# A change to a kernel

A Trainium2 kernel in Tile for eight cores. Each change is traced through the code before it is run; then its result is given, and at the end why.

## The inputs

From the reference program:

~~~python
kernel_name = 'mk_vit_tower_postln_d1_tok_img512_r4_aa7d07'
~~~

The reference program's inputs, by name, type and shape, before any split over the cores:

~~~text
x: bfloat16 [8, 32, 32, 29]
L0_tok_W: bfloat16 [29, 128]
L0_attn_Wl: bfloat16 [16, 128, 128]
L0_attn_bl: bfloat16 [16, 128]
L0_attn_Wq: bfloat16 [16, 128, 32]
L0_attn_Wk: bfloat16 [16, 128, 32]
L0_attn_Wv: bfloat16 [16, 128, 32]
L0_attn_Wo: bfloat16 [128, 512]
L0_attn_bo: bfloat16 [128]
L0_ffn_Wq: bfloat16 [128, 1024]
L0_ffn_bq: bfloat16 [1024]
L0_ffn_keys: bfloat16 [8, 2, 64, 64]
L0_ffn_w_down: bfloat16 [4096, 128]
L0_ffn_w_up: bfloat16 [4096, 128]
~~~

## The kernel

This version passes the check below.

~~~python
import heapq
import itertools
import math
import numpy as np
import concourse.bass as bass
from concourse import mybir
from concourse.masks import make_identity
from concourse.kernels.custom_comms.mesh import tile_mesh_allgather_device
BF = mybir.dt.bfloat16
F16 = mybir.dt.float16
F32 = mybir.dt.float32
AL = mybir.AluOpType
ACTF = mybir.ActivationFunctionType
AX = mybir.AxisListType
NB = 8
SHIFT = 25.0
def input_shard_spec():
    return {"x": (("core_a", "core_b", "hbm"), None, None, None)}
def _pe_table():
    pos = np.arange(2048, dtype=np.float32)[:, None]
    div = np.exp(np.arange(0, 128, 2, dtype=np.float32) * (-math.log(10000.0) / 128))
    pe = np.zeros((2048, 128), np.float32)
    pe[:, 0::2] = np.sin(pos * div)
    pe[:, 1::2] = np.cos(pos * div)
    return np.ascontiguousarray(pe[:1024])
def kernel(tc, ins, outs):
    nc = tc.nc
    out = outs[0]
    pe_d = nc.inline_tensor(_pe_table(), name="pe_table")
    with tc.tile_pool(name="const", bufs=1) as cp, \
         tc.tile_pool(name="attn", bufs=2) as ap, \
         tc.tile_pool(name="psS", bufs=2, space=bass.MemoryType.PSUM) as psS, \
         tc.tile_pool(name="psO", bufs=1, space=bass.MemoryType.PSUM) as psO:
      fin = cp.tile([128, NB, 128], BF, name="fin")
      KT = cp.tile([128, 4, 1024], F16, name="KT")
      V = cp.tile([128, NB, 16, 33], F16, name="V")
      Qbd = [cp.tile([128, 4, 4, 128], F16, name=f"Qbd{i}") for i in range(2)]
      rall = cp.tile([128, NB, 16], F32, name="rall")
      cand = [cp.tile([128, 8, 4, 8], F32, name=f"cand{i}") for i in range(2)]
      wdT = cp.tile([128, 32, 128], BF, name="wdT")
      BTbd = cp.tile([128, 4, 32, 64], BF, name="BTbd")
      PS = {}
      def mps(name):
          pool, tag = PS["pool"]
          return pool.tile([128, 512], F32, name=name, tag=tag)
      with tc.tile_pool(name="pro", bufs=1) as pro, \
           tc.tile_pool(name="psP", bufs=5, space=bass.MemoryType.PSUM) as psP:
        PS["pool"] = (psP, "p")
        x_sb = pro.tile([128, NB, 29], BF, name="x_sb")
        nc.sync.dma_start(out=x_sb[:], in_=ins["x"].rearrange("b h w f -> (b h w) f").rearrange("(k p) f -> p k f", p=128))
        W_sb = pro.tile([29, 128], BF, name="W_sb")
        nc.scalar.dma_start(out=W_sb[:], in_=ins["L0_tok_W"][:, :])
        pe_sb = pro.tile([128, NB, 128], F32, name="pe_sb")
        pe_r = pe_d[:, :].rearrange("(k p) d -> p k d", p=128)
        nc.scalar.dma_start(out=pe_sb[:, 0:2], in_=pe_r[:, 0:2])
        Wl_sb = pro.tile([128, 16, 128], BF, name="Wl_sb")
        wqkv_sb = pro.tile([128, 16, 3, 32], BF, name="wqkv_sb")
        Wl_r = ins["L0_attn_Wl"].rearrange("h o i -> o h i")
        nc.sync.dma_start(out=Wl_sb[:, 0:8, :], in_=Wl_r[:, 0:8, :])
        for i, nm in enumerate(("Wq", "Wk", "Wv")):
            (nc.scalar, nc.sync, nc.scalar)[i].dma_start(out=wqkv_sb[:, :, i, :], in_=ins["L0_attn_" + nm].rearrange("h i d -> i h d"))
        nc.sync.dma_start(out=Wl_sb[:, 8:16, :], in_=Wl_r[:, 8:16, :])
        bl_sb = pro.tile([16, 128], BF, name="bl_sb")
        nc.sync.dma_start(out=bl_sb[:], in_=ins["L0_attn_bl"][:, :])
        nc.scalar.dma_start(out=pe_sb[:, 2:8], in_=pe_r[:, 2:8])
        Wo_sb = pro.tile([128, 512], BF, name="Wo_sb")
        nc.sync.dma_start(out=Wo_sb[:], in_=ins["L0_attn_Wo"][:, :])
        bo_sb = pro.tile([1, 128], BF, name="bo_sb")
        nc.sync.dma_start(out=bo_sb[:], in_=ins["L0_attn_bo"].rearrange("(o m) -> o m", o=1))
        Wq2_sb = pro.tile([128, 1024], BF, name="Wq2_sb")
        nc.sync.dma_start(out=Wq2_sb[:], in_=ins["L0_ffn_Wq"][:, :])
        bq_sb = pro.tile([8, 128], BF, name="bq_sb")
        nc.sync.dma_start(out=bq_sb[:], in_=ins["L0_ffn_bq"].rearrange("(h x) -> h x", h=8))
        keys_sb = pro.tile([64, 8, 2, 64], BF, name="keys_sb")
        nc.sync.dma_start(out=keys_sb[:], in_=ins["L0_ffn_keys"].rearrange("h p n c -> n h p c"))
        wd_sb = pro.tile([128, 32, 128], BF, name="wd_sb")
        wu_sb = cp.tile([128, 32, 128], BF, name="wu_sb")
        for nm, t in (("w_down", wd_sb), ("w_up", wu_sb)):
            v = ins["L0_ffn_" + nm].rearrange("(i jh j) d -> jh i j d", i=64, jh=2)
            for jh in range(2):
                nc.sync.dma_start(out=t[64 * jh:64 * jh + 64, :, :], in_=v[jh])
        idb = cp.tile([128, 128], BF, name="idb")
        make_identity(nc, idb[:])
        idh = cp.tile([128, 128], F16, name="idh")
        nc.vector.tensor_copy(out=idh[:], in_=idb[:])
        ones = cp.tile([1, 128], F16, name="ones")
        nc.vector.memset(ones[:], 1.0)
        cmask = cp.tile([128, 4, 128], F16, name="cmask")
        nc.gpsimd.memset(cmask[:], 0.0)
        nc.gpsimd.affine_select(out=cmask[:], in_=cmask[:], pattern=[[0, 4], [1, 128]], compare_op=AL.is_ge, fill=-60000.0, base=0, channel_multiplier=-1)
        epsb = cp.tile([128, 1], F32, name="epsb")
        nc.vector.memset(epsb[:], 1e-5)
        nshift = cp.tile([128, 1], F32, name="nshift")
        nc.vector.memset(nshift[:], -SHIFT)
        nc.scalar.preload_act_table_set("natural_log_exp_and_others")
        for q in Qbd:
            nc.gpsimd.memset(q[:].rearrange("p a b c -> p (a b c)").bitcast(F32), 0.0)
        nc.gpsimd.memset(V[:, :, :, 32:33], 1.0)
        for c in cand:
            nc.gpsimd.memset(c[:], -3.0e38)
        xT = pro.tile([29, NB, 128], BF, name="xT")
        pxt = mps("pxt")
        pxtv = pxt[:].bitcast(BF).rearrange("p (k t) -> p k t", k=NB)
        for k in range(NB):
            nc.tensor.transpose(pxtv[0:29, k, :], x_sb[:, k, :], idb[:])
        nc.vector.tensor_copy(out=xT[:], in_=pxtv[0:29])
        h0 = cp.tile([128, NB, 128], F32, name="h0")
        h0h = pro.tile([128, NB, 128], F16, name="h0h")
        h0T = cp.tile([128, NB, 128], F16, name="h0T")
        pht = mps("pht")
        phtv = pht[:].bitcast(F16).rearrange("p (k t) -> p k t", k=NB)
        def embed(a, b):
            n = b - a
            pe_ps = mps("pemb")
            pv = pe_ps[:, 0:128 * n].rearrange("p (k d) -> p k d", k=n)
            for k in range(n):
                nc.tensor.matmul(pv[:, k, :], lhsT=xT[:, a + k, :], rhs=W_sb[:], start=True, stop=True)
            nc.vector.tensor_tensor(out=h0[:, a:b, :], in0=pv, in1=pe_sb[:, a:b, :], op=AL.add)
            nc.scalar.copy(out=h0h[:, a:b, :], in_=h0[:, a:b, :])
            for k in range(a, b):
                nc.tensor.transpose(phtv[:, k, :], h0h[:, k, :], idh[:])
            nc.vector.tensor_copy(out=h0T[:, a:b], in_=phtv[:, a:b])
        embed(0, 2)
        blT = pro.tile([128, 16], BF, name="blT")
        pbl = mps("pbl")
        nc.tensor.transpose(pbl[:, 0:8].bitcast(BF), bl_sb[:], idb[0:16, 0:16])
        nc.vector.tensor_copy(out=blT[:], in_=pbl[:, 0:8].bitcast(BF))
        M_sb = cp.tile([128, 3, 16, 32], F16, name="M_sb")
        for h0_ in range(0, 16, 5):
            n = min(5, 16 - h0_)
            pf = mps("pfold")
            for k in range(n):
                h = h0_ + k
                nc.tensor.matmul(pf[:, 96 * k:96 * k + 96], lhsT=Wl_sb[:, h, :], rhs=wqkv_sb[:, h].rearrange("p a b -> p (a b)"), start=True, stop=True)
            (nc.scalar.copy if h0_ % 2 else nc.vector.tensor_copy)(out=M_sb[:, :, h0_:h0_ + n, :].rearrange("p a h d -> p h a d"),
                           in_=pf[:, 0:96 * n].rearrange("p (h a d) -> p h a d", h=n, a=3))
        bcol = cp.tile([128, 2, 4], F16, name="bcol")
        pb = mps("pbcol")
        for a, w in ((0, 0), (1, 2)):
            for h in range(16):
                r = 32 * (h % 4)
                nc.tensor.matmul(pb[r:r + 32, 4 * a + h // 4:4 * a + h // 4 + 1], lhsT=wqkv_sb[:, h, w, :], rhs=blT[:, h:h + 1], start=True, stop=True, tile_position=(0, r))
        nc.vector.tensor_copy(out=bcol[:].rearrange("p a g -> p (a g)"), in_=pb[:, 0:8])
        Mf = M_sb[:].rearrange("p a h d -> p a (h d)")
        def qkv(b):
            lx = h0T[:, b, :]
            ps = {}
            def q0():
                ps[0] = mps("pQ")
                for g in range(4):
                    nc.tensor.matmul(ps[0][:, 128 * g:128 * g + 128], lhsT=Mf[:, 0, 128 * g:128 * g + 128], rhs=lx, start=True, stop=True)
            def q1():
                QT = ap.tile([128, 4, 128], F16, name="QT", tag="QT")
                nc.vector.tensor_tensor(out=QT[:], in0=ps[0][:].rearrange("p (g s) -> p g s", g=4), in1=bcol[:, 0, :].unsqueeze(2).broadcast_to([128, 4, 128]), op=AL.add)
                for h in range(4):
                    nc.sync.dma_start(out=Qbd[b % 2][32 * h:32 * h + 32, :, h, :], in_=QT[32 * h:32 * h + 32])
            def k0():
                ps[1] = mps("pK")
                for g in range(4):
                    nc.tensor.matmul(ps[1][:, 128 * g:128 * g + 128], lhsT=Mf[:, 1, 128 * g:128 * g + 128], rhs=lx, start=True, stop=True)
            def k1():
                nc.scalar.copy(out=KT[:, :, 128 * b:128 * b + 128], in_=ps[1][:].rearrange("p (g s) -> p g s", g=4))
            def v0():
                ps[2] = mps("pV")
                nc.tensor.matmul(ps[2][:], lhsT=lx, rhs=Mf[:, 2, :], start=True, stop=True)
            def v1():
                nc.scalar.copy(out=V[:, b, :, 0:32], in_=ps[2][:].rearrange("p (h d) -> p h d", h=16))
            return [q0, q1, k0, k1, v0, v1]
        for f in qkv(0):
            f()
        embed(2, 5)
        embed(5, 8)
        for f in qkv(1):
            f()
        WoT = cp.tile([128, 4, 128], BF, name="WoT")
        pwo = mps("pwo")
        pwov = pwo[:, 0:256].bitcast(BF).rearrange("p (c m) -> p c m", c=4)
        for c in range(4):
            nc.tensor.transpose(pwov[:, c, :], Wo_sb[:, 128 * c:128 * c + 128], idb[:])
        nc.vector.tensor_copy(out=WoT[:], in_=pwov)
        pbo = mps("pbo")
        for c in range(4):
            nc.tensor.matmul(pbo[0:1, 0:128], lhsT=bcol[:, 1, c:c + 1], rhs=WoT[:, c, :], start=(c == 0), stop=False)
        nc.tensor.matmul(pbo[0:1, 0:128], lhsT=ones[:, 0:1], rhs=bo_sb[:], start=False, stop=True)
        bo2 = cp.tile([1, 128], F16, name="bo2")
        nc.vector.tensor_copy(out=bo2[:], in_=pbo[0:1, 0:128])
        WqT = pro.tile([128, 8, 128], BF, name="WqT")
        pq = mps("pwq")
        pqv = pq[:].bitcast(BF).rearrange("p (h d) -> p h d", h=8)
        for h in range(8):
            nc.tensor.transpose(pqv[:, h, :], Wq2_sb[:, 128 * h:128 * h + 128], idb[:])
        nc.scalar.copy(out=WqT[:], in_=pqv)
        keysT = pro.tile([128, 8, 2, 64], BF, name="keysT")
        nc.gpsimd.memset(keysT[:], 0.0)
        pk = mps("pkeys")
        pkv = pk[:, 0:256].bitcast(BF).rearrange("p (h n) -> p h n", h=8)
        for h in range(8):
            nc.tensor.transpose(pkv[:, h, :], keys_sb[:, h].rearrange("n p c -> n (p c)"), idb[0:64, 0:64])
        for p in range(2):
            nc.vector.tensor_copy(out=keysT[64 * p:64 * p + 64, :, p, :], in_=pkv[64 * p:64 * p + 64])
        bqT = pro.tile([128, 8], BF, name="bqT")
        pbq = mps("pbq")
        nc.tensor.transpose(pbq[:, 0:4].bitcast(BF), bq_sb[:], idb[0:8, 0:8])
        nc.vector.tensor_copy(out=bqT[:], in_=pbq[:, 0:4].bitcast(BF))
        M2 = cp.tile([128, 2, 8, 64], F16, name="M2")
        B2 = cp.tile([1, 2, 8, 64], F16, name="B2")
        for g in range(2):
            pm = mps("pm2")
            pb = mps("pb2")
            for k in range(4):
                h = 4 * g + k
                rhs = keysT[:, h].rearrange("p a n -> p (a n)")
                nc.tensor.matmul(pm[:, 128 * k:128 * k + 128], lhsT=WqT[:, h, :], rhs=rhs, start=True, stop=True)
                nc.tensor.matmul(pb[0:1, 128 * k:128 * k + 128], lhsT=bqT[:, h:h + 1], rhs=rhs, start=True, stop=True)
            nc.scalar.copy(out=M2[:, :, 4 * g:4 * g + 4, :].rearrange("p a h n -> p h a n"), in_=pm[:].rearrange("p (h a n) -> p h a n", h=4, a=2))
            nc.vector.tensor_copy(out=B2[:, :, 4 * g:4 * g + 4, :].rearrange("p a h n -> p h a n"), in_=pb[0:1].rearrange("p (h a n) -> p h a n", h=4, a=2))
        M2f = M2[:].rearrange("p a h n -> p a (h n)")
        B2f = B2[:].rearrange("p a h n -> p a (h n)")
        def wd_transposes():
            for c in range(4):
                pw = mps("pwd")
                pwv = pw[:].bitcast(BF).rearrange("p (j e) -> p j e", j=8)
                for j in range(8):
                    nc.tensor.transpose(pwv[:, j, :], wd_sb[:, 8 * c + j, :], idb[:])
                nc.vector.tensor_copy(out=wdT[:, 8 * c:8 * c + 8, :], in_=pwv)
        wd_transposes()
        nc.gpsimd.memset(BTbd[:].rearrange("p a b c -> p (a b c)").bitcast(F32), 0.0)
      with tc.tile_pool(name="work", bufs=2, reuse_waits="tile") as wp, \
           tc.tile_pool(name="psU", bufs=1, space=bass.MemoryType.PSUM, reuse_waits="tile") as psU, \
           tc.tile_pool(name="psI", bufs=3, space=bass.MemoryType.PSUM, reuse_waits="tile") as psI, \
           tc.tile_pool(name="psM", bufs=1, space=bass.MemoryType.PSUM, reuse_waits="tile") as psM:
        PS["pool"] = (psM, "m")
        hall = cp.tile([128, NB, 128], F32, name="hall")
        FS = {}
        timeline = []
        count = itertools.count()
        def at(pos, fn):
            heapq.heappush(timeline, (pos, next(count), fn))
        def ln_stats(src):
            stt = ap.tile([128, 6], F32, name="bst", tag="bst")
            nc.vector.bn_stats(out=stt[:], in_=src[:])
            mv = ap.tile([128, 2], F32, name="mv", tag="mv")
            nc.vector.bn_aggr(out=mv[:], in_=stt[:])
            return mv
        def ln_rstd(mv):
            rs = ap.tile([128, 1], F32, name="rs", tag="rs")
            nc.scalar.activation(out=rs[:], in_=mv[:, 1:2], func=ACTF.Ln, bias=epsb[:])
            nc.scalar.activation(out=rs[:], in_=rs[:], func=ACTF.Exp, scale=-0.5)
            return rs
        def ln_apply(src, mv, rs, dst):
            nc.vector.tensor_scalar(out=dst, in0=src[:], scalar1=mv[:, 0:1], scalar2=rs[:], op0=AL.subtract, op1=AL.mult)
        def attn(b):
            L = {}
            Ps = {}
            po = {}
            pss_ = {}
            def s_exp(g, tb):
                ps = psS.tile([128, 512], F32, name="ps", tag="s")
                nc.tensor.matmul(ps[:], lhsT=KT[:, g, 128 * tb:128 * tb + 128], rhs=Qbd[b % 2][:, g].rearrange("p h s -> p (h s)"), start=True, stop=(tb != b))
                if tb == b:
                    nc.tensor.matmul(ps[:], lhsT=idh[:], rhs=cmask[:].rearrange("p h s -> p (h s)"), start=False, stop=True)
                pss_[g, tb] = ps
            def s_e(g, tb):
                ps = pss_[g, tb]
                P = ap.tile([128, 4, 128], BF, name="P", tag="P", bufs=20)
                nc.scalar.activation(out=P[:], in_=ps[:].rearrange("p (h s) -> p h s", h=4), func=ACTF.Exp, bias=nshift[:])
                Ps[g, tb] = P
            def pv(g, h):
                hf = g // 2
                if g == 0 and h == 0:
                    L["On"] = ap.tile([128, 16, 32], F16, name="On", tag="On")
                if g % 2 == 0 and h == 0:
                    po[hf] = psO.tile([128, 8, 33], F32, name="po", tag="o")
                hh = 4 * g + h
                for tb in range(b + 1):
                    nc.tensor.matmul(po[hf][:, hh % 8, :], lhsT=Ps[g, tb][:, h, :], rhs=V[:, tb, hh, :], start=(tb == 0), stop=(tb == b))
            def norm(hf):
                r = rall[:, b, 8 * hf:8 * hf + 8]
                nc.vector.reciprocal(out=r, in_=po[hf][:, :, 32])
                nc.vector.tensor_tensor(out=L["On"][:, 8 * hf:8 * hf + 8, :], in0=po[hf][:, :, 0:32], in1=r.unsqueeze(2).broadcast_to([128, 8, 32]), op=AL.mult)
            n = 4 * (b + 1)
            order = list(range(b, -1, -1))
            for g in range(4):
                for k, tb in enumerate(order):
                    pos = b + (g * (b + 1) + k + 0.3) / n
                    at(pos, lambda g=g, tb=tb: s_exp(g, tb))
                    at(pos + min(0.04, 1.1 / n), lambda g=g, tb=tb: s_e(g, tb))
                for h in range(4):
                    at(b + 0.25 * (g + 1) + 0.05 + 0.045 * h, lambda g=g, h=h: pv(g, h))
                if g % 2:
                    at(b + 0.25 * (g + 1) + 0.23, lambda g=g: norm(g // 2))
            def t0():
                L["pt"] = mps("pOT")[:, 0:256].bitcast(F16).rearrange("p (c s) -> p c s", c=4)
                Onf = L["On"][:].rearrange("p h d -> p (h d)")
                for c in range(4):
                    nc.tensor.transpose(L["pt"][:, c, :], Onf[:, 128 * c:128 * c + 128], idh[:])
            def t1():
                L["OT"] = ap.tile([128, 4, 128], F16, name="OT", tag="OT", bufs=1)
                nc.scalar.copy(out=L["OT"][:], in_=L["pt"])
            def t2():
                py = L["py"] = mps("py")
                for c in range(4):
                    nc.tensor.matmul(py[:, 0:128], lhsT=L["OT"][:, c, :], rhs=WoT[:, c, :], start=(c == 0), stop=False)
                nc.tensor.matmul(py[:, 0:128], lhsT=ones[:], rhs=bo2[:], start=False, stop=True)
            def t3():
                hres = L["hres"] = ap.tile([128, 128], F32, name="hres", tag="hres")
                nc.vector.tensor_tensor(out=hres[:], in0=L["py"][:, 0:128], in1=h0[:, b, :], op=AL.add)
                L["mv"] = ln_stats(hres)
            def t4():
                L["rs"] = ln_rstd(L["mv"])
            def t5():
                ln_apply(L["hres"], L["mv"], L["rs"], hall[:, b, :])
            for pos, fn in ((1.27, t0), (1.33, t1), (1.38, t2), (1.44, t3), (1.50, t4), (1.56, t5)):
                at(b + pos, fn)
        def f1(b):
            fs = FS[b] = {"hT": wp.tile([128, 128], F16, name="hT", tag="hT", bufs=3),
                          "AT": wp.tile([128, 32, 64], BF, name="AT", tag="AT"),
                          "BT": wp.tile([128, 32, 64], BF, name="BT", tag="BT", bufs=1)}
            h = hall[:, b, :]
            s = wp.tile([128, 2, 8, 64], F32, name="s", tag="sc", bufs=1)
            sf = s[:].rearrange("p a h n -> p a (h n)")
            st = wp.tile([128, 2, 8, 8], F32, name="st", tag="st", bufs=1)
            s1t, s2t = st[:, 0], st[:, 1]
            c = cand[b % 2]
            top = wp.tile([128, 8, 8], F32, name="top", tag="top", bufs=1)
            ex = wp.tile([128, 8, 8], F32, name="ex", tag="ex", bufs=1)
            Z = wp.tile([128, 8], F32, name="Z", tag="Z", bufs=1)
            off = wp.tile([128, 2, 8], F32, name="off", tag="off", bufs=1)
            ab = wp.tile([128, 2, 8], F32, name="ab", tag="ab", bufs=1)
            ta = wp.tile([128, 8], F32, name="ta", tag="ta", bufs=1)
            thr = wp.tile([128, 2, 8, 2], F32, name="thr", tag="thr", bufs=1)
            d = wp.tile([128, 2, 8, 64], F32, name="d", tag="d", bufs=1)
            e = wp.tile([128, 2, 8, 64], BF, name="e", tag="e", bufs=1)
            A = wp.tile([128, 4, 8, 64], BF, name="A", tag="A", bufs=1)
            B = wp.tile([128, 4, 8, 64], BF, name="B", tag="B", bufs=1)
            dA = wp.tile([128, 4, 8, 64], BF, name="dA", tag="dA", bufs=1)
            dB = wp.tile([128, 4, 8, 64], BF, name="dB", tag="dB", bufs=1)
            lt = wp.tile([128, 8, 64], BF, name="lt", tag="lt", bufs=1)
            e1, e2 = e[:, 0], e[:, 1]
            def bc_s(p):
                return s[:, p].unsqueeze(1).broadcast_to([128, 2, 8, 64])
            def bc_v(v):
                return v.rearrange("p h r -> p r h").unsqueeze(3).broadcast_to([128, 2, 8, 64])
            hh = wp.tile([128, 128], F16, name="hh", tag="hh")
            T = {}
            def c0():
                nc.vector.tensor_copy(out=hh[:], in_=h)
            def c1():
                T["pt"] = mps("phT")[:, 0:64].bitcast(F16)
                nc.tensor.transpose(T["pt"], hh[:], idh[:])
            def c2():
                nc.vector.tensor_copy(out=fs["hT"][:], in_=T["pt"])
            def sc0(p):
                T[p] = mps("pss")
                nc.tensor.matmul(T[p][:], lhsT=fs["hT"][:], rhs=M2f[:, p, :], start=True, stop=False)
                nc.tensor.matmul(T[p][:], lhsT=ones[:], rhs=B2f[:, p, :], start=False, stop=True)
            def sc1(p):
                nc.scalar.copy(out=sf[:, p, :], in_=T[p][:])
            def mx(p):
                for k in range(8):
                    nc.vector.max(out=st[:, p, k, :], in_=s[:, p, k, :])
            def eqA():
                nc.gpsimd.tensor_tensor(out=dA[:, 0:2], in0=bc_s(0), in1=bc_v(s1t[:, :, 0:2]), op=AL.subtract)
            def eqB():
                nc.gpsimd.tensor_tensor(out=dB[:, 2:4], in0=bc_s(1), in1=bc_v(s2t[:, :, 0:2]), op=AL.subtract)
            def cnd():
                nc.vector.tensor_tensor(out=c[:, :, 0, :], in0=s2t, in1=s1t[:, :, 0:1].broadcast_to([128, 8, 8]), op=AL.add)
                nc.vector.tensor_tensor(out=c[:, :, 1, 0:4], in0=s2t[:, :, 0:4], in1=s1t[:, :, 1:2].broadcast_to([128, 8, 4]), op=AL.add)
                nc.vector.tensor_tensor(out=c[:, :, 2, 0:6], in0=s1t[:, :, 2:8], in1=s2t[:, :, 0:1].broadcast_to([128, 8, 6]), op=AL.add)
                nc.vector.tensor_tensor(out=c[:, :, 3, 0:2], in0=s1t[:, :, 2:4], in1=s2t[:, :, 1:2].broadcast_to([128, 8, 2]), op=AL.add)
                for k in range(8):
                    nc.vector.max(out=top[:, k, :], in_=c[:, k].rearrange("p a b -> p (a b)"))
                nc.vector.tensor_tensor(out=ex[:], in0=top[:], in1=top[:, :, 0:1].broadcast_to([128, 8, 8]), op=AL.subtract)
            def ab1():
                nc.scalar.activation(out=ab[:], in_=st[:, :, :, 0], func=ACTF.Abs, scale=2.5e-7)
            def ab2():
                nc.scalar.activation(out=ta[:], in_=top[:, :, 7], func=ACTF.Abs, scale=2.5e-7)
                nc.scalar.activation(out=ex[:], in_=ex[:], func=ACTF.Exp)
            def ab3():
                nc.vector.tensor_tensor(out=ab[:, 0], in0=ab[:, 0], in1=ab[:, 1], op=AL.add)
            def thrs():
                nc.vector.tensor_tensor(out=ta[:], in0=top[:, :, 7], in1=ta[:], op=AL.subtract)
                nc.vector.tensor_tensor(out=ta[:], in0=ta[:], in1=ab[:, 0], op=AL.subtract)
                nc.vector.tensor_tensor(out=thr[:], in0=ta[:].unsqueeze(1).unsqueeze(3).broadcast_to([128, 2, 8, 2]), in1=st[:, :, :, 0:2], op=AL.subtract)
                nc.gpsimd.tensor_tensor(out=dA[:, 2:4], in0=bc_s(0), in1=bc_v(thr[:, 1]), op=AL.subtract)
                nc.gpsimd.tensor_tensor(out=dB[:, 0:2], in0=bc_s(1), in1=bc_v(thr[:, 0]), op=AL.subtract)
            def zsum():
                nc.vector.reduce_sum(out=Z[:], in_=ex[:], axis=AX.X)
            def zln():
                nc.scalar.activation(out=Z[:], in_=Z[:], func=ACTF.Ln)
            def offs():
                nc.vector.tensor_tensor(out=off[:, 1], in0=s2t[:, :, 0], in1=Z[:], op=AL.add)
            def expo(p):
                nc.gpsimd.tensor_tensor(out=d[:, p], in0=s[:, p], in1=(s1t[:, :, 0:1] if p == 0 else off[:, 1].unsqueeze(2)).broadcast_to([128, 8, 64]), op=AL.subtract)
            def expe(p):
                nc.scalar.activation(out=e[:, p], in_=d[:, p], func=ACTF.Exp)
            def mA0():
                nc.vector.tensor_scalar(out=lt[:], in0=dA[:, 1], scalar1=0.0, scalar2=None, op0=AL.is_lt)
                nc.vector.tensor_scalar(out=A[:, 0:2], in0=dA[:, 0:2], scalar1=0.0, scalar2=None, op0=AL.is_equal)
            def mA1():
                nc.vector.tensor_tensor(out=lt[:], in0=lt[:], in1=e1, op=AL.mult)
                nc.vector.tensor_tensor(out=A[:, 1], in0=A[:, 1], in1=e1, op=AL.mult)
            def mB0():
                nc.vector.tensor_scalar(out=dB[:, 2:4], in0=dB[:, 2:4], scalar1=0.0, scalar2=None, op0=AL.is_equal)
            def mA2():
                nc.vector.tensor_scalar(out=dA[:, 2:4], in0=dA[:, 2:4], scalar1=0.0, scalar2=None, op0=AL.is_ge)
                nc.vector.tensor_tensor(out=A[:, 2:4], in0=dA[:, 2:4], in1=lt[:].unsqueeze(1).broadcast_to([128, 2, 8, 64]), op=AL.mult)
            def mB1():
                nc.vector.tensor_scalar(out=dB[:, 0:2], in0=dB[:, 0:2], scalar1=0.0, scalar2=None, op0=AL.is_ge)
            def pB():
                nc.vector.tensor_tensor(out=B[:], in0=dB[:], in1=e2.unsqueeze(1).broadcast_to([128, 4, 8, 64]), op=AL.mult)
            def tr(src, dst):
                nc.vector.transpose(
                    out=dst[:].rearrange("p t i -> p (t i)").bitcast(F32).rearrange("p (t i) -> p i t", t=32),
                    in_=src[:].rearrange("p r h i -> p (r h i)").bitcast(F32).rearrange("p (k i) -> p i k", k=32))
            for pos, fn in ((1.565, c0), (1.61, c1), (1.67, c2), (1.72, lambda: sc0(0)), (1.77, lambda: sc1(0)), (1.775, lambda: sc0(1)), (1.825, lambda: sc1(1)),
                            (1.84, lambda: mx(0)), (1.88, lambda: mx(1)), (1.89, eqA), (1.891, lambda: expo(0)), (1.95, eqB), (1.95, ab1),
                            (1.98, cnd), (2.0, lambda: expe(0)), (2.04, ab2), (2.05, ab3), (2.06, mA0), (2.11, zsum), (2.12, thrs), (2.14, mA1), (2.16, zln),
                            (2.18, mB0), (2.23, offs), (2.231, lambda: expo(1)), (2.31, mA2), (2.36, lambda: tr(A, fs["AT"])), (2.42, mB1), (2.43, lambda: expe(1)),
                            (2.48, pB), (2.53, lambda: tr(B, fs["BT"]))):
                at(b + pos, fn)
        def f2(b):
            G = wp.tile([128, 128, 32], BF, name="G", tag="G")
            fs = FS[b]
            AT, BT, hT = fs["AT"], fs["BT"], fs["hT"]
            def gate(c):
                pg = psI.tile([128, 4, 4, 32], F32, name="pg", tag="i")
                for t3 in range(4):
                    t2 = 4 * c + t3
                    for jh in range(2):
                        nc.tensor.matmul(pg[64 * jh:64 * jh + 64, t3], lhsT=AT[:, t2, :], rhs=BTbd[:, :, t2, 32 * jh:32 * jh + 32],
                                         start=True, stop=True, tile_position=(0, 64 * jh))
                pgs[c] = pg
            def gate1(c):
                pg = pgs[c]
                (nc.scalar.copy if b < NB - 2 or c % 2 else nc.vector.tensor_copy)(out=G[:].rearrange("p (q t) j -> p t q j", q=4)[:, 4 * c:4 * c + 4], in_=pg[:])
            def spread():
                for q in range(4):
                    nc.sync.dma_start(out=BTbd[32 * q:32 * q + 32, q], in_=BT[32 * q:32 * q + 32])
            po = {}
            vs = {}
            pgs = {}
            pis = {}
            def down(c4):
                pi = psI.tile([128, 4, 128], F32, name="pi", tag="i")
                for k in range(4):
                    nc.tensor.matmul(pi[:, k, :], lhsT=wdT[:, 4 * c4 + k, :], rhs=hT[:], start=True, stop=True)
                pis[c4] = pi
            def mulv(c4):
                pi = pis[c4]
                v = vs[c4] = wp.tile([128, 4, 128], BF, name="v", tag="v", bufs=3)
                nc.vector.scalar_tensor_tensor(out=v[:], in0=pi[:], scalar=0.0, in1=G[:, :, 4 * c4:4 * c4 + 4].rearrange("p t j -> p j t"), op0=AL.max, op1=AL.mult)
            def up(c4):
                if c4 == 0:
                    po[0] = psU.tile([128, 128], F32, name="pout", tag="u")[:]
                for k in range(4):
                    nc.tensor.matmul(po[0], lhsT=vs[c4][:, k, :], rhs=wu_sb[:, 4 * c4 + k, :], start=(c4 == 0 and k == 0), stop=(c4 == 7 and k == 3))
            L = {}
            def u1():
                L["o"] = wp.tile([128, 128], F32, name="o", tag="o", bufs=1)
                nc.vector.tensor_tensor(out=L["o"][:], in0=po[0], in1=hall[:, b, :], op=AL.add)
                L["mv"] = ln_stats(L["o"])
            def u2():
                L["rs"] = ln_rstd(L["mv"])
            def u3():
                ln_apply(L["o"], L["mv"], L["rs"], fin[:, b, :])
            at(b + 2.57, spread)
            for c in range(8):
                at(b + 2.75 + 0.05 * c, lambda c=c: gate(c))
                at(b + 2.75 + 0.05 * c + 0.04, lambda c=c: gate1(c))
                at(b + 3.17 + 0.05 * c, lambda c=c: down(c))
                at(b + 3.17 + 0.05 * c + 0.04, lambda c=c: mulv(c))
                at(b + 3.17 + 0.05 * c + 0.10, lambda c=c: up(c))
            at(b + 3.68, u1)
            at(b + 3.74, u2)
            at(b + 3.80, u3)
        for b in range(NB):
            attn(b)
            at(b + 1.564, lambda b=b: f1(b))
            at(b + 2.56, lambda b=b: f2(b))
            if 1 <= b < NB - 1:
                for pos, f in zip((0.46, 0.52, 0.53, 0.58, 0.585, 0.635), qkv(b + 1)):
                    at(b + pos, f)
        with tc.manual_schedule(engines={mybir.EngineType.PE, mybir.EngineType.Activation, mybir.EngineType.DVE, mybir.EngineType.Pool}):
            while timeline:
                heapq.heappop(timeline)[2]()
      with tc.tile_pool(name="ev", bufs=1) as ep:
        every = ep.tile([128, 8, NB * 128], BF, name="every")
        tile_mesh_allgather_device(tc, every[:], fin[:].rearrange("p k d -> p (k d)"), "R p f -> S p R f", replica_groups=[list(range(8))])
        for r in range(8):
            (nc.sync if r % 2 else nc.scalar).dma_start(out=out[r].rearrange("(k p) d -> p k d", p=128), in_=every[:, r, :].rearrange("p (k d) -> p k d", k=NB))
~~~

## The check

Each version is built for the chip and then run in the instruction-level simulator with its race detector on. The run must end, and the outputs must be finite and agree with the reference within bounds. A version can fail by a data race, a semaphore race, a deadlock, NaN or inf, wrong values, a read of memory that it has not written, or a refusal by the build. The simulator fills memory that was never written with NaN and refuses most reads of bytes that still belong to an earlier tile. Tile gives a tile its slot at its first write; tiles of one tag take their slots in the order in which the code first writes them, while other ready work may be reordered; a deadlock over slots is found when the kernel is built.

## Change 1, to the kernel above

~~~diff
--- before.py
+++ after.py
@@ -88,10 +88,6 @@
         cmask = cp.tile([128, 4, 128], F16, name="cmask")
         nc.gpsimd.memset(cmask[:], 0.0)
         nc.gpsimd.affine_select(out=cmask[:], in_=cmask[:], pattern=[[0, 4], [1, 128]], compare_op=AL.is_ge, fill=-60000.0, base=0, channel_multiplier=-1)
-        epsb = cp.tile([128, 1], F32, name="epsb")
-        nc.vector.memset(epsb[:], 1e-5)
-        nshift = cp.tile([128, 1], F32, name="nshift")
-        nc.vector.memset(nshift[:], -SHIFT)
         nc.scalar.preload_act_table_set("natural_log_exp_and_others")
         for q in Qbd:
             nc.gpsimd.memset(q[:].rearrange("p a b c -> p (a b c)").bitcast(F32), 0.0)
@@ -244,11 +240,17 @@
             return mv
         def ln_rstd(mv):
             rs = ap.tile([128, 1], F32, name="rs", tag="rs")
-            nc.scalar.activation(out=rs[:], in_=mv[:, 1:2], func=ACTF.Ln, bias=epsb[:])
+            nc.scalar.activation(out=rs[:], in_=mv[:, 1:2], func=ACTF.Ln, bias=1e-5)
             nc.scalar.activation(out=rs[:], in_=rs[:], func=ACTF.Exp, scale=-0.5)
             return rs
         def ln_apply(src, mv, rs, dst):
             nc.vector.tensor_scalar(out=dst, in0=src[:], scalar1=mv[:, 0:1], scalar2=rs[:], op0=AL.subtract, op1=AL.mult)
+        A0 = [0.0]
+        for b in range(NB):
+            A0.append(A0[-1] + max(0.5, 4 * (b + 1) / 20))
+        O = [A0[1]]
+        for b in range(1, NB):
+            O.append(max(A0[b + 1], O[-1] + 1))
         def attn(b):
             L = {}
             Ps = {}
@@ -263,7 +265,7 @@
             def s_e(g, tb):
                 ps = pss_[g, tb]
                 P = ap.tile([128, 4, 128], BF, name="P", tag="P", bufs=20)
-                nc.scalar.activation(out=P[:], in_=ps[:].rearrange("p (h s) -> p h s", h=4), func=ACTF.Exp, bias=nshift[:])
+                nc.scalar.activation(out=P[:], in_=ps[:].rearrange("p (h s) -> p h s", h=4), func=ACTF.Exp, bias=-SHIFT)
                 Ps[g, tb] = P
             def pv(g, h):
                 hf = g // 2
@@ -278,17 +280,18 @@
                 r = rall[:, b, 8 * hf:8 * hf + 8]
                 nc.vector.reciprocal(out=r, in_=po[hf][:, :, 32])
                 nc.vector.tensor_tensor(out=L["On"][:, 8 * hf:8 * hf + 8, :], in0=po[hf][:, :, 0:32], in1=r.unsqueeze(2).broadcast_to([128, 8, 32]), op=AL.mult)
+            a, dur = A0[b], A0[b + 1] - A0[b]
             n = 4 * (b + 1)
             order = list(range(b, -1, -1))
             for g in range(4):
                 for k, tb in enumerate(order):
-                    pos = b + (g * (b + 1) + k + 0.3) / n
+                    pos = a + dur * (g * (b + 1) + k + 0.3) / n
                     at(pos, lambda g=g, tb=tb: s_exp(g, tb))
-                    at(pos + min(0.04, 1.1 / n), lambda g=g, tb=tb: s_e(g, tb))
+                    at(pos + min(0.04, 1.1 * dur / n), lambda g=g, tb=tb: s_e(g, tb))
                 for h in range(4):
-                    at(b + 0.25 * (g + 1) + 0.05 + 0.045 * h, lambda g=g, h=h: pv(g, h))
+                    at(a + dur * 0.25 * (g + 1) + 0.05 + min(0.045, 0.045 * dur) * h, lambda g=g, h=h: pv(g, h))
                 if g % 2:
-                    at(b + 0.25 * (g + 1) + 0.23, lambda g=g: norm(g // 2))
+                    at(a + dur * 0.25 * (g + 1) + 0.05 + min(0.18, 0.18 * dur), lambda g=g: norm(g // 2))
             def t0():
                 L["pt"] = mps("pOT")[:, 0:256].bitcast(F16).rearrange("p (c s) -> p c s", c=4)
                 Onf = L["On"][:].rearrange("p h d -> p (h d)")
@@ -311,7 +314,7 @@
             def t5():
                 ln_apply(L["hres"], L["mv"], L["rs"], hall[:, b, :])
             for pos, fn in ((1.27, t0), (1.33, t1), (1.38, t2), (1.44, t3), (1.50, t4), (1.56, t5)):
-                at(b + pos, fn)
+                at(O[b] - 1 + pos, fn)
         def f1(b):
             fs = FS[b] = {"hT": wp.tile([128, 128], F16, name="hT", tag="hT", bufs=3),
                           "AT": wp.tile([128, 32, 64], BF, name="AT", tag="AT"),
@@ -408,7 +411,7 @@
             def mB1():
                 nc.vector.tensor_scalar(out=dB[:, 0:2], in0=dB[:, 0:2], scalar1=0.0, scalar2=None, op0=AL.is_ge)
             def pB():
-                nc.vector.tensor_tensor(out=B[:], in0=dB[:], in1=e2.unsqueeze(1).broadcast_to([128, 4, 8, 64]), op=AL.mult)
+                (nc.gpsimd if b < NB - 2 else nc.vector).tensor_tensor(out=B[:], in0=dB[:], in1=e2.unsqueeze(1).broadcast_to([128, 4, 8, 64]), op=AL.mult)
             def tr(src, dst):
                 nc.vector.transpose(
                     out=dst[:].rearrange("p t i -> p (t i)").bitcast(F32).rearrange("p (t i) -> p i t", t=32),
@@ -418,7 +421,7 @@
                             (1.98, cnd), (2.0, lambda: expe(0)), (2.04, ab2), (2.05, ab3), (2.06, mA0), (2.11, zsum), (2.12, thrs), (2.14, mA1), (2.16, zln),
                             (2.18, mB0), (2.23, offs), (2.231, lambda: expo(1)), (2.31, mA2), (2.36, lambda: tr(A, fs["AT"])), (2.42, mB1), (2.43, lambda: expe(1)),
                             (2.48, pB), (2.53, lambda: tr(B, fs["BT"]))):
-                at(b + pos, fn)
+                at(O[b] - 1 + pos, fn)
         def f2(b):
             G = wp.tile([128, 128, 32], BF, name="G", tag="G")
             fs = FS[b]
@@ -464,23 +467,23 @@
                 L["rs"] = ln_rstd(L["mv"])
             def u3():
                 ln_apply(L["o"], L["mv"], L["rs"], fin[:, b, :])
-            at(b + 2.57, spread)
+            at(O[b] + 1.57, spread)
             for c in range(8):
-                at(b + 2.75 + 0.05 * c, lambda c=c: gate(c))
-                at(b + 2.75 + 0.05 * c + 0.04, lambda c=c: gate1(c))
-                at(b + 3.17 + 0.05 * c, lambda c=c: down(c))
-                at(b + 3.17 + 0.05 * c + 0.04, lambda c=c: mulv(c))
-                at(b + 3.17 + 0.05 * c + 0.10, lambda c=c: up(c))
-            at(b + 3.68, u1)
-            at(b + 3.74, u2)
-            at(b + 3.80, u3)
+                at(O[b] + 1.75 + 0.095 * c, lambda c=c: gate(c))
+                at(O[b] + 1.75 + 0.095 * c + 0.05, lambda c=c: gate1(c))
+                at(O[b] + 2.54 + 0.075 * c, lambda c=c: down(c))
+                at(O[b] + 2.54 + 0.075 * c + 0.05, lambda c=c: mulv(c))
+                at(O[b] + 2.54 + 0.075 * c + 0.11, lambda c=c: up(c))
+            at(O[b] + 3.24, u1)
+            at(O[b] + 3.30, u2)
+            at(O[b] + 3.36, u3)
         for b in range(NB):
             attn(b)
-            at(b + 1.564, lambda b=b: f1(b))
-            at(b + 2.56, lambda b=b: f2(b))
+            at(O[b] + 0.564, lambda b=b: f1(b))
+            at(O[b] + 1.56, lambda b=b: f2(b))
             if 1 <= b < NB - 1:
                 for pos, f in zip((0.46, 0.52, 0.53, 0.58, 0.585, 0.635), qkv(b + 1)):
-                    at(b + pos, f)
+                    at(A0[b] + (A0[b + 1] - A0[b]) * (pos - 0.3), f)
         with tc.manual_schedule(engines={mybir.EngineType.PE, mybir.EngineType.Activation, mybir.EngineType.DVE, mybir.EngineType.Pool}):
             while timeline:
                 heapq.heappop(timeline)[2]()
~~~

### Trace

1. The hunks in order.
 - Hunk 1 removes `epsb` and `nshift` and their memsets.
 - Hunk 2 gives `bias=1e-5` to the Ln and builds the lists `A0` and `O`.
 - Hunk 3 gives `bias=-SHIFT` to the Exp in `s_e`, which reads the PSUM tag "s" and writes the tag "P".
 - Hunk 4 moves `s_exp`, `s_e`, `pv` and `norm` (tags "s", "P", "o", "On") to positions scaled by `dur`.
 - Hunk 5 moves `t0` to `t5` (tag "m" in PSUM, one slot).
 - Hunk 6 moves `pB` to the Pool engine for b < 6, on SBUF tiles.
 - Hunk 7 moves the `f1` steps (tag "m" through `c1`, `sc0`).
 - Hunk 8 moves the `f2` steps (tags "i", "u", "v", "G").
 - Hunk 9 moves the calls of `f1` and `f2` and the steps of `qkv(b + 1)` (tag "m", KT, V, Qbd).

2. The numbers. The durations `max(0.5, 4 * (b + 1) / 20)` are 0.5, 0.5, 0.6, 0.8, 1.0, 1.2, 1.4, 1.6. So `A0` is 0, 0.5, 1.0, 1.6, 2.4, 3.4, 4.6, 6.0, 7.6. `O` is 0.5, 1.5, 2.5, 3.5, 4.5, 5.5, 6.5, 7.6, because `O[-1] + 1` wins until the last entry.

3. Are the float biases legal? The Trainium skill's page "ScalarE: Activation LUTs" allows scale and bias as immediates or per-partition pointers. Neither removed name is read elsewhere in the new text. How the builder turns a float into an operand is not printed; nothing here shows a fault.

4. `pB` on Pool: `B`, `dB` and `e` are SBUF tiles from `wp`, so GpSimd has no PSUM operand. Its writer and the reader `tr(B, ...)` on DVE are ordered by Tile's tracking.

5. Attention slots. Tag "s" has two slots; `s_exp` steps are 0.05 or more apart and `s_e` follows by 0.04, so each tile is read before the next matmul is issued. For tag "P", b = 7 makes 8 tiles a group, and the last `pv` of a group comes 0.185 after its quarter, which is under 4 further tiles. About 12 are live, against `bufs=20`.

6. Tag "o" has one slot. For b = 0, `norm(1)` is at 0.5 + 0.05 + 0.09 = 0.64 and the next `pv(0, 0)` at 0.675. For b = 3 these are 2.594 and 2.70; for b = 6, 6.23 and 6.45. Inside a block, `pv(2, 0)` comes 0.25 dur after the half mark's offset, later than `norm(0)` at 0.18 dur or less. Order holds.

7. "On" has two slots. On(4) is first written at about 3.13 and On(2) is read by `t0` at 2.77; On(7) is written at about 7.03 and On(5) is read at 5.77. `norm` of b = 7 at 7.83 precedes its `t0` at 7.87. Closed.

8. `qkv(b + 1)` data. `q1` overwrites `Qbd[(b + 1) % 2]` at `A0[b]` + 0.22 dur, after the last `s_exp` of b - 1, which lies before `A0[b]`. KT and V of block b + 1 are written before `A0[b + 1]`, where they are first read.

9. Tag "m": `tc.tile_pool(name="psM", bufs=1, ...)`, so one slot serves pOT, py, phT, pss, pQ, pK and pV. For b = 0 to 6, `t0`/`t1` fall at O + 0.27/0.33, `t2`/`t3` at O + 0.38/0.44, and `c1`/`c2` at O + 0.61/0.67. `qkv` falls at A0[b] + dur times 0.16, 0.22, 0.23, 0.28, 0.285, 0.335. Do these now interleave badly?

10. First trip, b = 1: 0.58, 0.61, 0.615, 0.64, 0.6425, 0.6675. All six lie before `t0` of block 0 at 0.77. No overlap.

11. b = 2: q0 1.096, c1 of block 0 at 1.11, q1 1.132, k0 1.138, k1 1.168, c2 1.17, v0 1.171. The slot passes pQ, phT, pK, pV. c1 on PE waits for q1 on DVE, and k0 waits for c2 on DVE. On DVE between them stands `norm(1)` of block 1 at 1.14, which needs a `pv` at 1.1175, ahead of k0 on PE. Overlapped, but every wait points to work that can run.

12. b = 3: q0 = 1.6 + 0.8 × 0.16 = 1.728, q1 1.776, k0 1.784, k1 1.824, v0 1.828, v1 1.868. Block 1 has O[1] = 1.5, so `t0` is at 1.77 and `t1` at 1.83. The heap therefore runs q0, t0, q1, k0, k1, v0, t1, v1.

13. The tiles take slot "m" in the order of first writes: pQ, pOT, pK, pV. pOT is written by `nc.tensor.transpose(L["pt"], ...)` and read only by `t1`: `nc.scalar.copy(out=L["OT"][:], in_=L["pt"])`. So k0's matmul into pK must wait for `t1` to free the slot.

14. Both readers are on ScalarE. `k1` is `nc.scalar.copy(out=KT[...], in_=ps[1]...)` at 1.824, and `t1` is at 1.83. ScalarE is in the set given to `tc.manual_schedule(engines={...})`, and the Trainium skill's TensorE page states that ScalarE's queue is strict FIFO. k1 waits for k0, k0 waits for t1, and t1 stands behind k1. That is a cycle, with no second slot to break it.

15. Could ScalarE take t1 first? Free reordering would do so, since t1's input is ready; but the loop runs inside the manual schedule naming Activation, evidently so that the written order holds. Its implementation is not printed, so some doubt remains. The unchanged kernel also overlapped here (v0 at 0.585, c1 at 0.61, v1 at 0.635), but there c1 waits for v1 on ACT and c2 follows on DVE, so no reader stood behind its own successor.

16. Remaining trips. b = 4 ends at 2.735, before `t0` at 2.77. For b = 5, v1 at 3.802 frees the slot for `t0` at 3.77, and t1 at 3.83 follows v1 on ACT in slot order. For b = 6, q0 at 4.824 waits for t1 at 4.83, t2 waits for q1 at 4.908, and k0 at 4.922 waits for t3 at 4.94; k1 on ACT at 4.992 is later than t1. Only b = 3 inverts.

17. `f2`: gate and down share tag "i" with three slots. Gates end at O + 2.465 and downs begin at 2.54, each read 0.05 later. `u1` at O + 3.24 follows the last `up` at 3.175. Closed.

18. Weighing: the only fault found is the slot cycle pOT → pK at b = 3. It follows from the fixed issue order, not from timing, and would be met while the kernel is built. No missing write, illegal space or unordered access outranks it. The forecast is a deadlock over the single slot of tag "m"; the reservation is how rigid the manual order is on ScalarE.

Verdict before the run: it deadlocks (chance of passing: 12 in 100).

### Result

The version deadlocked.

~~~text
concourse.bass_interp.DeadlockException: Deadlock detected!
Tile pK_850 (needed by I-851, InstMatmult from kernel.py::156) is waiting for a slot of tag 'm' of pool 'psM' (bufs=1); all of that tag's slots are held by pOT_839.
If the tiles on a line above must be live at the same time, raise bufs= for their tag or give some of them another tag.
Core 0, ins I-852, InstMatmult from kernel.py::156 deadlocked waiting for instruction I-851, InstMatmult from kernel.py::156 to start in instruction I-852
Core 0, ins I-853, InstMatmult from kernel.py::156 deadlocked waiting for instruction I-852, InstMatmult from kernel.py::156 to start in instruction I-853
Core 0, ins I-860, InstMatmult from kernel.py::261 deadlocked waiting for instruction I-854, InstMatmult from kernel.py::156 to start in instruction I-860
Core 0, ins I-861, InstMatmult from kernel.py::263 deadlocked waiting for instruction I-860, InstMatmult from kernel.py::261 to start in instruction I-861
Core 0, ins I-862, InstTensorCopy from kernel.py::158 deadlocked waiting for instruction I-851, InstMatmult from kernel.py::156 to complete in instruction I-862
Core 0, ins I-862, InstTensorCopy from kernel.py::158 deadlocked waiting for instruction I-853, InstMatmult from kernels/t
~~~

## Trying a fix

Steps 13 and 14 found it: pK_850, needed by I-851, waits for pOT_839, while the k1 copy I-862 waits for I-851 and I-853 ahead of t1. A repair must keep qkv tiles from interleaving with pOT; moving its steps also clears the overlaps at b = 2, 5, 6.

~~~diff
--- before.py
+++ after.py
@@ -484,5 +484,5 @@
             if 1 <= b < NB - 1:
                 for pos, f in zip((0.46, 0.52, 0.53, 0.58, 0.585, 0.635), qkv(b + 1)):
-                    at(A0[b] + (A0[b + 1] - A0[b]) * (pos - 0.3), f)
+                    at(A0[b] + min(A0[b + 1] - A0[b], 0.8) * (pos - 0.46), f)
         with tc.manual_schedule(engines={mybir.EngineType.PE, mybir.EngineType.Activation, mybir.EngineType.DVE, mybir.EngineType.Pool}):
             while timeline:
~~~

The six steps now span 0.5 to 0.5875, 1.0 to 1.105, 1.6 to 1.74, 2.4 to 2.54, 3.4 to 3.54 and 4.6 to 4.74. Each span misses every tag "m" lifetime of t0 to t3, c1, c2, sc0 and sc1; the tightest gaps are 1.105 to 1.11 and 1.74 to 1.77. The last s_exp of block b - 1 still precedes q1. A fault hidden by the deadlock, in the float biases or pB on Pool, is the remaining risk. Chance of passing: 88 in 100.

The patched version passed the check.

The run confirms that the new positions of the `qkv` steps cure the cycle in the simulator; the patched version was not run on a chip. For b = 4 to 6 these steps no longer scale with `dur`. "must keep qkv tiles from interleaving" is too strong: by the positions in step 16, q0 stood between t0 and t1, and py between pQ and pK, at b = 6 without a cycle. The tightest gaps also include 4.74 to 4.77, as small as 1.74 to 1.77.

## Why change 1 failed

With one slot, the tile written next waits for the last reader of the tile before it, and no engine may hold a later tile's reader ahead of that read. The rule comes from the code: `bufs=1` on `psM` and the engines listed in `manual_schedule`. In the earlier passing kernel `t0` to `t3` ended at b + 0.44, before `q0` at b + 0.46, so pOT never came between two `qkv` tiles.

On a chip. The build stops while the instructions are being ordered, so no program exists and nothing reaches a chip.

The trace in hindsight. Steps 12 to 14 decided the case.

One step is false. Step 1 says "Hunk 9 moves the calls"; the diff has eight hunks, and those calls lie in the eighth with the `f2` steps.

Step 15 rested on a guess that the manual schedule keeps ScalarE's written order; the deadlock bears it out. Step 17 compared gates and downs of one block only and left out that the next block's gates, from O + 2.75, overlap these downs; three slots suffice there, since each read follows by 0.05. The immediate biases, whose lowering step 3 left open, remain in the patched version, which passes the check.

To carry over. When the positions of a hand-ordered schedule are rescaled by differing factors, list for each single-slot tag the first writes and the freeing reads of every block. Check that nothing ahead of the freeing read on its engine waits, directly or through other engines, for the tile that needs that slot; a later tile's reader standing there is the plainest case.
